# A change to a kernel

A Trainium2 kernel in Tile for eight cores. Each change is traced through the code before it is run; then its result is given, and at the end why.

## The inputs

From the reference program:

~~~python
kernel_name = 'mk_perceiver_d1_seqx_r2_7561ce'
~~~

The reference program's inputs, by name, type and shape, before any split over the cores:

~~~text
x: bfloat16 [2, 128, 512]
ctx_1024: bfloat16 [2, 2048, 512]
L0_xattn_Wq: bfloat16 [512, 512]
L0_xattn_bq: bfloat16 [512]
L0_xattn_Wk: bfloat16 [512, 512]
L0_xattn_bk: bfloat16 [512]
L0_xattn_Wv: bfloat16 [512, 512]
L0_xattn_bv: bfloat16 [512]
L0_xattn_Wo: bfloat16 [512, 512]
L0_xattn_bo: bfloat16 [512]
L0_attn_W_Q: bfloat16 [512, 512]
L0_attn_W_K: bfloat16 [512, 512]
L0_attn_W_V: bfloat16 [512, 512]
L0_ffn_W_r: bfloat16 [512, 512]
L0_ffn_W_k: bfloat16 [512, 512]
L0_ffn_W_v: bfloat16 [512, 512]
L0_ffn_mu_r: bfloat16 [512]
L0_ffn_mu_k: bfloat16 [512]
~~~

## The kernel

This version passes the check below.

~~~python
import numpy as np
import ml_dtypes
import concourse.bass as bass
import concourse.tile as tile
from concourse import mybir
ALU = mybir.AluOpType
ACT = mybir.ActivationFunctionType
AX = mybir.AxisListType
ET = mybir.EngineType
BF = mybir.dt.bfloat16
F32 = mybir.dt.float32
I32 = mybir.dt.int32
RG = [list(range(8))]
SCALE = float(1.0 / np.sqrt(32.0))
EPS = 1e-5
SAFE = 36.0
TW = ("L0_attn_W_Q", "L0_attn_W_K", "L0_attn_W_V", "L0_ffn_W_r", "L0_ffn_W_k", "L0_ffn_W_v")
VECS = ("L0_xattn_bq", "L0_xattn_bk", "L0_xattn_bv", "L0_xattn_bo", "L0_ffn_mu_r", "L0_ffn_mu_k")
def input_shard_spec():
    spec = {w: (("core_b", "hbm"), "core_a") for w in TW}
    spec["ctx_1024"] = ("core_a", ("core_b", "hbm"), None)
    return spec
def _const_tables():
    n = np.arange(128)
    ident = (n[:, None] == n[None, :]).astype(np.float32)
    b, j, p8 = n // 32, (n // 8) % 4, n % 8
    perm = (n[:, None] == (j * 32 + b * 8 + p8)[None, :]).astype(np.float32)
    negm = np.where(n[:, None] % 8 == n[None, :] % 8, 0.0, -30000.0).astype(np.float32)
    blk = (n[:, None] // 32 == np.arange(4)[None, :]).astype(np.float32)
    big = np.concatenate([ident, blk, perm, negm], axis=1).astype(ml_dtypes.bfloat16)
    hal = np.ones((8, 128, 1), np.float32)
    hal[0] = 0.0
    return big, hal
def kernel(tc, ins, outs):
    nc = tc.nc
    out = outs[0]
    big_np, hal_np = _const_tables()
    c_big = nc.inline_tensor(big_np, name="c_big")
    c_hal = nc.inline_tensor(hal_np, name="c_hal")
    with (
        tc.sbuf_pool(name="sb", bufs=1) as sb,
        tc.psum_pool(name="ps", bufs=1) as ps,
        tc.manual_schedule(),
    ):
        def two(tag, name):
            return ps.tile([128, 2, 512], F32, name=name, tag=tag)
        def one(tag, name, dt=F32):
            return ps.tile([128, 512] if dt == F32 else [128, 1024], dt, name=name, tag=tag)
        def tl(shape, name, dt=BF, **kw):
            return sb.tile(shape, dt, name=name, **kw)
        junk = tl([128, 512], "junk")
        nc.vector.memset(junk[:], 0.0)
        xb = tl([128, 512], "xb")
        ctxT = tl([128, 4, 512], "ctxT")
        wq = tl([128, 4, 512], "wq")
        wk = tl([128, 4, 512], "wk")
        wv = tl([128, 4, 512], "wv")
        wo = tl([128, 4, 512], "wo")
        w6 = tl([128, 6, 2, 128], "w6")
        veca = tl([8, 128], "veca")
        vecb = tl([16, 128], "vecb")
        ib = tl([128, 132], "ib")
        pn = tl([128, 256], "pn")
        hal = tl([128, 1], "hal", F32)
        xo = tl([32, 512], "xo")
        def w4(name, lo, hi):
            return ins[name].rearrange("(k p) f -> p k f", p=128)[:, :, lo:hi]
        nc.sync.dma_start_transpose(out=ctxT[:], in_=ins["ctx_1024"][0])
        pid_a = nc.scalar.partition_id()
        nc.scalar.dma_start(
            out=xb[:], in_=ins["x"][bass.ds(pid_a // 4, 1), :, :].rearrange("a q f -> q (a f)")
        )
        nc.scalar.dma_start(out=ib[:], in_=c_big[:, 0:132])
        nc.scalar.dma_start(out=wk[:, :, 256:512], in_=w4("L0_xattn_Wk", 256, 512))
        nc.scalar.preload_act_table_set("natural_log_exp_and_others")
        def vec_load(i):
            dst = veca[4 * i : 4 * i + 4, :] if i < 2 else vecb[4 * i - 8 : 4 * i - 4, :]
            nc.gpsimd.dma_start(out=dst, in_=ins[VECS[i]].rearrange("(a f) -> a f", a=4))
        nc.gpsimd.dma_start(out=wk[:, :, 0:256], in_=w4("L0_xattn_Wk", 0, 256))
        for i in (1, 0, 2, 3, 4, 5):
            vec_load(i)
        nc.gpsimd.dma_start(out=wq[:], in_=w4("L0_xattn_Wq", 0, 512))
        nc.gpsimd.dma_start(out=wv[:], in_=w4("L0_xattn_Wv", 0, 512))
        nc.gpsimd.dma_start(out=wo[:], in_=w4("L0_xattn_Wo", 0, 512))
        for i, w in enumerate(TW):
            nc.sync.dma_start_transpose(out=w6[:, i], in_=ins[w][:, :])
        pid_sp = nc.sync.partition_id()
        nc.sync.dma_start(out=pn[:], in_=c_big[:, 132:388])
        for a in range(2):
            nc.sync.dma_start(out=xo[16 * a : 16 * a + 16, :], in_=ins["x"][a, bass.ds(pid_sp * 16, 16), :])
        nc.sync.dma_start(out=hal[:], in_=c_hal[bass.ds(pid_sp, 1), :, :].rearrange("a p f -> p (a f)"))
        ident = ib[:, 0:128]
        blk = ib[:, 128:132]
        perm = pn[:, 0:128]
        negm = pn[:, 128:256]
        ones = tl([128, 128], "ones")
        onem = tl([128, 128], "onem")
        onec = tl([128, 1], "onec", F32)
        ism = tl([128, 32], "ism")
        nc.gpsimd.memset(ones[:], 1.0)
        nc.gpsimd.memset(onem[:], 1.0 / 512.0)
        nc.gpsimd.memset(onec[:], 1.0)
        mhalf = tl([128, 32], "mhalf", F32)
        nc.gpsimd.memset(mhalf[:], -0.5)
        epsc = tl([128, 1], "epsc", F32)
        nc.vector.memset(epsc[:], EPS)
        pid_v = nc.vector.partition_id()
        prev = (pid_v + 7) % 8
        wt = tl([128, 8, 12, 128], "wt")
        rcv = tl([128, 8, 128], "rcv")
        hrc = tl([128, 8, 10], "hrc")
        fin = tl([64, 8, 256], "fin")
        t = one("B0", "warm")
        for i in range(10):
            nc.tensor.matmul(t[:], lhsT=junk[:, 0:128], rhs=junk[:], start=True, stop=True)
        st = tl([128, 6], "st", F32)
        mv = tl([128, 2], "mv", F32)
        lv = tl([128, 1], "lv", F32)
        rs = tl([128, 1], "rs", F32)
        xn = tl([128, 512], "xn")
        vcol = tl([128, 24], "vcol", F32)
        bqs = tl([128, 4], "bqs", F32)
        bq, bk, bo = vcol[:, 0:4], vcol[:, 4:8], vcol[:, 12:16]
        kT = tl([128, 4, 512], "kT")
        qT = tl([128, 4, 128], "qT")
        qa = tl([128, 4, 128], "qa")
        xnT = tl([128, 4, 128], "xnT")
        kmx = tl([128, 4], "kmx", F32)
        kbl = tl([128, 4, 4], "kbl")
        viob = tl([128, 4], "viob")
        vjk = tl([128, 4, 4], "vjk")
        cnt = tl([128, 4], "cnt", F32)
        safe = tl([128, 4], "safe", F32)
        pts = [tl([128, 4, 4, 128], "pt%d" % g) for g in range(4)]
        v = tl([128, 4, 512], "v")
        snd = tl([128, 8, 2, 4, 16], "snd")
        hsnd = tl([128, 10], "hsnd")
        bvb = tl([128, 4], "bvb")
        mur, muk = vcol[:, 16:20], vcol[:, 20:24]
        omr = tl([128, 4], "omr", F32)
        omk = tl([128, 4], "omk", F32)
        kt_ = [two("P2", "k0")[:, 0], two("P0", "k1")[:, 0], two("P1", "k2")[:, 0], None]
        qt_ = {}
        vt_ = {}
        def kproj(m, lo=0, hi=4):
            for k in range(lo, hi):
                nc.tensor.matmul(
                    kt_[m],
                    lhsT=wk[:, k, m * 128 : (m + 1) * 128],
                    rhs=ctxT[:, k, :],
                    start=(k == 0),
                    stop=(k == 3),
                )
        def kevac(m, eng):
            if eng == "a":
                nc.scalar.activation(kT[:, m], kt_[m], ACT.Identity, bias=bk[:, m : m + 1])
            else:
                nc.vector.tensor_scalar(kT[:, m], kt_[m], bk[:, m : m + 1], None, ALU.add)
        def kmax(m):
            nc.vector.tensor_reduce(
                kmx[:, m : m + 1], kT[:, m], axis=AX.X, op=ALU.max, apply_absolute_value=True
            )
        def kblk(m):
            nc.vector.tensor_scalar(kbl[:, m], blk, kmx[:, m : m + 1], None, ALU.mult)
        def qproj(m):
            qt_[m] = one("B%d" % ((m + 1) % 2), "q%d" % m)
            for k in range(4):
                nc.tensor.matmul(
                    qt_[m][:, 0:128],
                    lhsT=wq[:, k, m * 128 : (m + 1) * 128],
                    rhs=xnT[:, k, :],
                    start=(k == 0),
                    stop=(k == 3),
                )
        def qevac_a(m):
            nc.scalar.activation(qT[:, m], qt_[m][:, 0:128], ACT.Identity, bias=bqs[:, m : m + 1], scale=SCALE)
        def qevac(m):
            nc.vector.tensor_scalar(qT[:, m], qt_[m][:, 0:128], bq[:, m : m + 1], SCALE, ALU.add, ALU.mult)
        def qabs2(m):
            nc.vector.scalar_tensor_tensor(qa[:, m], qT[:, m], -1.0, qT[:, m], ALU.mult, ALU.max)
        def bound(g):
            nc.tensor.matmul(
                tb[:, 4 * g : 4 * g + 4], lhsT=qa[:, g, :], rhs=kbl[:, g, :], start=True, stop=True
            )
        def viol(g, n=1):
            nc.vector.tensor_scalar(
                vjk[:, g : g + n],
                tb[:, 4 * g : 4 * g + 4 * n].rearrange("p (g j) -> p g j", j=4),
                SAFE,
                0.0,
                ALU.is_gt,
                ALU.max,
                accum_out=viob[:, g : g + 1],
            )
        def gate(g):
            nc.tensor.matmul(tb[:, 16 + g : 17 + g], lhsT=ones[:], rhs=viob[:, g : g + 1], start=True, stop=True)
        def safeg(g):
            nc.vector.tensor_scalar(safe[:, g : g + 1], tb[:, 16 + g : 17 + g], 0.5, None, ALU.is_lt)
        def scores(g, t, lo=0, hi=4):
            for kt in range(lo, hi):
                for j in range(4):
                    nc.tensor.matmul(
                        t[j // 2][:, j % 2, kt * 128 : (kt + 1) * 128],
                        lhsT=kT[32 * j : 32 * j + 32, g, kt * 128 : (kt + 1) * 128],
                        rhs=qT[32 * j : 32 * j + 32, g, :],
                        start=True,
                        stop=True,
                    )
        def scores_pair(g, i, t):
            for kt in range(4):
                for j in (2 * i, 2 * i + 1):
                    nc.tensor.matmul(
                        t[i][:, j % 2, kt * 128 : (kt + 1) * 128],
                        lhsT=kT[32 * j : 32 * j + 32, g, kt * 128 : (kt + 1) * 128],
                        rhs=qT[32 * j : 32 * j + 32, g, :],
                        start=True,
                        stop=True,
                    )
        def expo(g, i, t):
            nc.scalar.activation(
                pts[g][:, 2 * i : 2 * i + 2].rearrange("p j k q -> p j (k q)"),
                t[i][:],
                ACT.Exp,
                scale=safe[:, min(g, 2) : min(g, 2) + 1],
            )
        def vproj(s, lo=0, hi=4):
            if lo == 0:
                vt_[s] = one("B%d" % ((s + 1) % 2), "v%d" % s)
            for k in range(lo, hi):
                nc.tensor.matmul(
                    vt_[s][:],
                    lhsT=ctxT[:, k, s * 128 : (s + 1) * 128],
                    rhs=wv[:, k, :],
                    start=(k == 0),
                    stop=(k == 3),
                )
        def vevac(s):
            nc.vector.tensor_copy(v[:, s], vt_[s][:])
        def pv(g, z, dst):
            for kt in range(4):
                for j in range(4):
                    nc.tensor.matmul(
                        dst[32 * j : 32 * j + 32, :],
                        lhsT=ones[:, 0:32] if z else v[:, kt, g * 128 + 32 * j : g * 128 + 32 * j + 32],
                        rhs=pts[g][:, j, kt, :],
                        start=(kt == 0),
                        stop=(kt == 3),
                    )
        nc.vector.bn_stats(st[:], xb[:])
        nc.vector.bn_aggr(mv[:], st[:])
        nc.scalar.activation(lv[:], mv[:, 1:2], ACT.Ln, bias=epsc[:])
        nc.scalar.activation(rs[:], lv[:], ACT.Exp, scale=-0.5)
        kproj(0, 0, 3)
        t = one("B0", "pveca", BF)
        nc.tensor.transpose(t[:, 0:8], veca[:, :], ident[0:8, 0:8])
        kproj(0, 3, 4)
        nc.vector.tensor_copy(vcol[:, 0:8], t[:, 0:8])
        kproj(1)
        kevac(0, "v")
        nc.vector.tensor_scalar(xn[:], xb[:], mv[:, 0:1], rs[:], ALU.subtract, ALU.mult)
        kevac(1, "a")
        kmax(0)
        kblk(0)
        nc.vector.tensor_scalar(bqs[:], bq, SCALE, None, ALU.mult)
        kproj(2, 0, 2)
        t = one("B1", "pxt", BF)
        for k in range(4):
            nc.tensor.transpose(t[:, k * 128 : (k + 1) * 128], xn[:, k * 128 : (k + 1) * 128], ident)
        nc.scalar.copy(xnT[:].rearrange("p a b -> p (a b)"), t[:, 0:512])
        kmax(1)
        kblk(1)
        kproj(2, 2, 4)
        kt_[3] = one("B0", "k3")[:]
        kproj(3, 0, 1)
        qproj(0)
        kevac(2, "a")
        qevac_a(0)
        qabs2(0)
        kproj(3, 1, 4)
        kevac(3, "a")
        tb = two("P2", "tb")[:, 0]
        bound(0)
        viol(0)
        sA = (two("P0", "s0a"), two("P1", "s0b"))
        scores(0, sA, 0, 2)
        gate(0)
        scores(0, sA, 2, 4)
        safeg(0)
        expo(0, 0, sA)
        qproj(1)
        kmax(2)
        qevac(1)
        qabs2(1)
        qproj(2)
        qevac(2)
        qproj(3)
        expo(0, 1, sA)
        sB = [two("P0", "s1a"), None]
        scores_pair(1, 0, sB)
        bound(1)
        viol(1)
        vproj(0, 0, 1)
        gate(1)
        kblk(2)
        safeg(1)
        qabs2(2)
        expo(1, 0, sB)
        qevac(3)
        kmax(3)
        kblk(3)
        qabs2(3)
        vproj(0, 1, 2)
        sB[1] = two("P1", "s1b")
        scores_pair(1, 1, sB)
        expo(1, 1, sB)
        vproj(0, 2, 4)
        bound(2)
        bound(3)
        viol(2, 2)
        vproj(1, 0, 1)
        gate(2)
        safeg(2)
        sC = (two("P2", "s2a"), two("P0", "s2b"))
        vproj(1, 1, 2)
        scores(2, sC)
        expo(2, 0, sC)
        with tc.collective(
            replica_groups=RG, shared_outs=[wt[:], rcv[:], hrc[:], fin[:]], sems=5
        ) as cc:
            s_w0, s_a, s_w1, s_h, s_f = cc.sems
            def wbcast(h):
                inc = cc.remote_dma_broadcast_einops(
                    wt[:, :, 6 * h : 6 * h + 6, :],
                    w6[:, 3 * h : 3 * h + 3].rearrange("p w k d -> p (w k) d"),
                    remote_sem=(s_w0, s_w1)[h],
                    repeat="R p w f -> S p R w f",
                )
                cc.wait_inc((s_w0, s_w1)[h], inc, acquire=[wt[:, :, 6 * h : 6 * h + 6, :]])
            vevac(0)
            vproj(1, 2, 4)
            t = one("B1", "pvecb", BF)
            nc.tensor.transpose(t[:, 0:16], vecb[:, :], ident[0:16, 0:16])
            nc.vector.tensor_copy(vcol[:, 8:24], t[:, 0:16])
            vevac(1)
            expo(2, 1, sC)
            vproj(2)
            vevac(2)
            nc.vector.tensor_copy(bvb[:], vcol[:, 8:12])
            nc.vector.tensor_scalar(omk[:], muk, -1.0, 1.0, ALU.mult, ALU.add)
            nc.vector.tensor_scalar(omr[:], mur, -1.0, 1.0, ALU.mult, ALU.add)
            nc.vector.memset(hsnd[:, 9:10], 0.0)
            nc.vector.tensor_reduce(cnt[:, 0:1], safe[:, 0:3], axis=AX.X, op=ALU.min)
            nc.vector.tensor_scalar(omk[:], omk[:], hal[:], None, ALU.mult)
            nc.vector.tensor_scalar(omr[:], omr[:], hal[:], None, ALU.mult)
            nc.vector.tensor_scalar(hsnd[:, 8:9], cnt[:, 0:1], 0.5, None, ALU.is_lt)
            sA = (two("P1", "s3a"), two("P2", "s3b"))
            scores(3, sA)
            expo(3, 0, sA)
            expo(3, 1, sA)
            vproj(3)
            vevac(3)
            pvt = {0: one("B1", "pv0"), 1: one("B0", "pv1")}
            tp2 = two("P0", "tp2")
            pvt[2] = tp2[:, 0]
            def pvevac(g):
                nc.vector.tensor_copy(
                    snd[:, :, :, g, :], pvt[g][:, 0:256].rearrange("p (z s q) -> p s z q", z=2, s=8)
                )
            for g in (0, 1, 2):
                pv(g, 1, pvt[g][:, 128:256])
                pv(g, 0, pvt[g][:, 0:128])
                pvevac(g)
            pz3 = one("B1", "pz3")
            pv(3, 1, pz3[:, 0:128])
            nc.scalar.copy(snd[:, :, 1, 3, :], pz3[:, 0:128].rearrange("p (s q) -> p s q", s=8))
            pv(3, 0, tp2[:, 1, 0:128])
            nc.vector.tensor_copy(snd[:, :, 0, 3, :], tp2[:, 1, 0:128].rearrange("p (s q) -> p s q", s=8))
            def one(tag, name, dt=F32):
                if tag in ("B2", "T"):
                    return tp2[:, 0 if tag == "B2" else 1]
                return ps.tile([128, 512] if dt == F32 else [128, 1024], dt, name=name, tag=tag)
            wbcast(0)
            inc_a = cc.remote_dma_broadcast_einops(
                rcv[:],
                snd[:].rearrange("p s z g q -> p s (z g q)"),
                remote_sem=s_a,
                rearrange="R p S f -> S p R f",
            )
            cc.wait_inc(s_a, inc_a, acquire=[rcv[:]])
            wbcast(1)
            def wtl(w):
                return lambda k, m: wt[:, 4 * (k // 2) + m, 2 * w + k % 2, :]
            def mm44(dst, lhs, rhs, start, stop=True):
                for m in range(4):
                    for k in range(4):
                        nc.tensor.matmul(
                            dst[:, m * 32 : (m + 1) * 32],
                            lhsT=lhs(k, m),
                            rhs=rhs[:, k],
                            start=start and k == 0,
                            stop=stop and k == 3 and (start or m == 3),
                        )
            def woT(k, m):
                return wo[:, k, m * 128 : (m + 1) * 128]
            def qkv(dst, lhs, cols):
                lo, hi = cols
                for k in range(4):
                    for j in range(4):
                        nc.tensor.matmul(
                            dst[32 * j : 32 * j + 32, lo * 128 : hi * 128],
                            lhsT=lhs(k),
                            rhs=wt[:, 4 * (k // 2) : 4 * (k // 2) + 4, :, 32 * j : 32 * j + 32].rearrange(
                                "p m (w kk) d -> p kk w m d", kk=2
                            )[:, k % 2, lo:hi],
                            start=(k == 0),
                            stop=(k == 3),
                        )
            t = two("P1", "pbv")[:, 0]
            for m in range(4):
                for k in range(4):
                    nc.tensor.matmul(
                        t[:, m : m + 1], lhsT=woT(k, m), rhs=bvb[:, k : k + 1], start=(k == 0), stop=(k == 3)
                    )
            bsum = tl([128, 4], "bsum", F32)
            nc.vector.tensor_tensor(bsum[:], t[:, 0:4], bo, ALU.add)
            t = one("B0", "pxo", BF)
            for k in range(4):
                nc.tensor.transpose(t[:, k * 32 : (k + 1) * 32], xo[:, k * 128 : (k + 1) * 128], ident[0:32, 0:32])
            xpb = tl([128, 4, 32], "xpb", F32)
            nc.vector.tensor_tensor(
                xpb[:],
                t[:, 0:128].rearrange("p (a b) -> p a b", a=4),
                bsum[:].unsqueeze(2).to_broadcast([128, 4, 32]),
                ALU.add,
            )
            xhi = tl([128, 128], "xhi")
            xlo = tl([128, 128], "xlo")
            xpf = xpb[:].rearrange("p a b -> p (a b)")
            nc.vector.tensor_copy(xhi[:], xpf)
            nc.vector.tensor_tensor(xlo[:], xpf, xhi[:], ALU.subtract)
            res_t = one("B1", "res")
            res = res_t[:, 0:128]
            nc.tensor.matmul(res, lhsT=ident, rhs=xhi[:], start=True, stop=False)
            nc.tensor.matmul(res, lhsT=ident, rhs=xlo[:], start=False, stop=False)
            res2_t = one("B2", "res2")
            res2 = res2_t[:, 0:128]
            nc.tensor.matmul(res2, lhsT=ident, rhs=xhi[:], start=True, stop=False)
            nc.tensor.matmul(res2, lhsT=ident, rhs=xlo[:], start=False, stop=False)
            wsum = tl([128, 384], "wsum", F32)
            t = two("P2", "pws")
            qkv(t[:, 0], lambda k: ones[:, 0:32], (0, 3))
            nc.scalar.copy(wsum[:], t[:, 0, 0:384])
            for j in range(4):
                nc.gpsimd.tensor_copy(ism[32 * j : 32 * j + 32, :], ident[32 * j : 32 * j + 32, 32 * j : 32 * j + 32])
            rv = rcv[:].rearrange("p (a i) f -> p a i f", a=2)
            z1 = tl([128, 2, 2, 64], "z1")
            nc.vector.tensor_tensor(z1[:], rv[:, :, 0:2, 64:128], rv[:, :, 2:4, 64:128], ALU.add)
            z2 = tl([128, 2, 64], "z2", F32)
            nc.vector.tensor_tensor(z2[:], z1[:, :, 0], z1[:, :, 1], ALU.add)
            lz = tl([128, 128], "lz", F32)
            rz = tl([128, 128], "rz", F32)
            nc.scalar.activation(lz[:], z2[:].rearrange("p a f -> p (a f)"), ACT.Ln)
            nc.scalar.activation(rz[:], lz[:], ACT.Exp, scale=-1.0)
            o1 = tl([128, 2, 2, 64], "o1")
            nc.vector.tensor_tensor(o1[:], rv[:, :, 0:2, 0:64], rv[:, :, 2:4, 0:64], ALU.add)
            o2 = tl([128, 2, 64], "o2", F32)
            nc.vector.tensor_tensor(o2[:], o1[:, :, 0], o1[:, :, 1], ALU.add)
            atb = tl([128, 4, 32], "atb")
            nc.vector.tensor_tensor(
                atb[:].rearrange("p g (a q) -> p a g q", a=2),
                o2[:].rearrange("p a (g q) -> p a g q", g=4),
                rz[:].rearrange("p (a g q) -> p a g q", a=2, g=4),
                ALU.mult,
            )
            mm44(res, woT, atb, False)
            x1b = tl([128, 4, 32], "x1b")
            nc.vector.tensor_copy(x1b[:].rearrange("p a b -> p (a b)"), res)
            tst = one("T", "pst")
            for c in (0, 1):
                for k in range(4):
                    for j in range(4):
                        nc.tensor.matmul(
                            tst[32 * j : 32 * j + 32, 0:1] if c == 0 else tst[32 * j : 32 * j + 32, 32:64],
                            lhsT=x1b[:, k, :],
                            rhs=onem[:, 0:1] if c == 0 else x1b[:, k, :],
                            start=(k == 0),
                            stop=(k == 3),
                        )
            xl = lambda k: x1b[:, k, :]
            tK = one("B0", "pK")
            tQ = two("P2", "pQ")
            tV = two("P1", "pV")
            qkv(tK, xl, (1, 2))
            qkv(tQ[:, 0], xl, (0, 1))
            qkv(tV[:, 0], xl, (2, 3))
            nmean = tl([128, 1], "nmean", F32)
            nc.vector.tensor_scalar(nmean[:], tst[:, 0:1], -1.0, None, ALU.mult)
            gj = tl([128, 32], "gj", F32)
            esq = tl([128, 1], "esq", F32)
            nc.vector.scalar_tensor_tensor(
                gj[:], tst[:, 32:64], 1.0 / 512.0, ism[:], ALU.mult, ALU.mult, accum_out=esq[:]
            )
            var1 = tl([128, 1], "var1", F32)
            nc.vector.tensor_scalar(var1[:], tst[:, 0:1], nmean[:], esq[:], ALU.mult, ALU.add)
            lv1 = tl([128, 1], "lv1", F32)
            rs1 = tl([128, 1], "rs1", F32)
            nc.scalar.activation(lv1[:], var1[:], ACT.Ln, bias=epsc[:])
            nc.scalar.activation(rs1[:], lv1[:], ACT.Exp, scale=-0.5)
            kc = tl([128, 128], "kc", F32)
            krow = tl([128, 4, 32], "krow")
            nc.vector.scalar_tensor_tensor(
                kc[:], wsum[:, 128:256], nmean[:], tK[:, 128:256], ALU.mult, ALU.add
            )
            nc.vector.tensor_scalar(krow[:].rearrange("p a b -> p (a b)"), kc[:], rs1[:], None, ALU.mult)
            qc = tl([128, 4, 32], "qc", F32)
            nc.vector.scalar_tensor_tensor(
                qc[:].rearrange("p a b -> p (a b)"), wsum[:, 0:128], nmean[:], tQ[:, 0, 0:128], ALU.mult, ALU.add
            )
            qm = tl([128, 4], "qm", F32)
            nc.vector.tensor_reduce(qm[:], qc[:], axis=AX.X, op=ALU.max)
            qs = tl([128, 4, 32], "qs", F32)
            nc.vector.tensor_tensor(qs[:], qc[:], qm[:].unsqueeze(2).to_broadcast([128, 4, 32]), ALU.subtract)
            qe = tl([128, 4, 32], "qe", F32)
            nc.scalar.activation(qe[:], qs[:], ACT.Exp, scale=rs1[:])
            vrow = tl([128, 4, 32], "vrow")
            nc.vector.scalar_tensor_tensor(
                vrow[:].rearrange("p a b -> p (a b)"),
                wsum[:, 256:384],
                nmean[:],
                tV[:, 0, 256:384],
                ALU.mult,
                ALU.add,
            )
            tk = one("B0", "ptk")
            tvp = one("T", "ptv")
            for hq in range(4):
                for b in range(4):
                    nc.tensor.matmul(
                        tk[32 * b : 32 * b + 32, 32 * hq : 32 * hq + 32],
                        lhsT=krow[:, hq, :],
                        rhs=perm[:, 32 * b : 32 * b + 32],
                        start=True,
                        stop=True,
                    )
            mm44(res2, woT, atb, False, False)
            tkv = tk[:, 0:128].rearrange("p (h q) -> p h q", q=8)
            km = tl([128, 8], "km", F32)
            nc.vector.tensor_reduce(km[:], tkv.rearrange("p h q -> p q h"), axis=AX.X, op=ALU.max)
            ks = tl([128, 16, 8], "ks", F32)
            nc.vector.tensor_tensor(ks[:], tkv, km[:].unsqueeze(1).to_broadcast([128, 16, 8]), ALU.subtract)
            ke = tl([128, 16, 8], "ke")
            nc.scalar.activation(ke[:], ks[:], ACT.Exp)
            qsum = tl([128, 4], "qsum", F32)
            nc.vector.tensor_reduce(qsum[:], qe[:], axis=AX.X, op=ALU.add)
            qr = tl([128, 4], "qr", F32)
            nc.vector.reciprocal(qr[:], qsum[:])
            qn = tl([128, 4, 32], "qn")
            nc.vector.scalar_tensor_tensor(
                qn[:], qe[:], rs1[:], qr[:].unsqueeze(2).to_broadcast([128, 4, 32]), ALU.mult, ALU.mult
            )
            for b in range(4):
                for hq in range(4):
                    nc.tensor.matmul(
                        tvp[32 * hq : 32 * hq + 32, 32 * b : 32 * b + 32],
                        lhsT=perm[:, 32 * b : 32 * b + 32],
                        rhs=vrow[:, hq, :],
                        start=True,
                        stop=True,
                    )
            vb = tl([128, 4, 32], "vb")
            nc.scalar.copy(vb[:].rearrange("p a b -> p (a b)"), tvp[:, 0:128])
            tq = one("B1", "ptq")
            for hq in range(4):
                for b in range(4):
                    nc.tensor.matmul(
                        tq[32 * b : 32 * b + 32, 32 * hq : 32 * hq + 32],
                        lhsT=qn[:, hq, :],
                        rhs=perm[:, 32 * b : 32 * b + 32],
                        start=True,
                        stop=True,
                    )
            ta = [two("P%d" % (i + 1), "pa%d" % i) for i in range(2)]
            for b in range(4):
                nc.tensor.matmul(ta[b // 2][:, b % 2, 0:128], lhsT=ident, rhs=negm, start=True, stop=False)
            ksum = tl([128, 8], "ksum", F32)
            nc.vector.tensor_reduce(ksum[:], ke[:].rearrange("p h q -> p q h"), axis=AX.X, op=ALU.add)
            kr = tl([128, 8], "kr", F32)
            nc.vector.reciprocal(kr[:], ksum[:])
            qb = tl([128, 16, 8], "qb")
            nc.vector.tensor_tensor(
                qb[:],
                tq[:, 0:128].rearrange("p (h q) -> p h q", q=8),
                kr[:].unsqueeze(1).to_broadcast([128, 16, 8]),
                ALU.mult,
            )
            kef = ke[:].rearrange("p h q -> p (h q)")
            qbf = qb[:].rearrange("p h q -> p (h q)")
            for b in range(4):
                nc.tensor.matmul(
                    ta[b // 2][:, b % 2, 0:128],
                    lhsT=kef[32 * b : 32 * b + 32, :],
                    rhs=qbf[32 * b : 32 * b + 32, :],
                    start=False,
                    stop=True,
                )
            am = tl([128, 4, 128], "am")
            nc.vector.tensor_scalar(am[:, 0:2], ta[0][:, :, 0:128], 0.0, None, ALU.max)
            nc.scalar.activation(am[:, 2:4], ta[1][:, :, 0:128], ACT.Relu)
            for b in range(4):
                for j in range(4):
                    nc.tensor.matmul(
                        res2[32 * j : 32 * j + 32, :].rearrange("p (h b q) -> p b h q", h=4, b=4)[:, b],
                        lhsT=vb[:, b, :],
                        rhs=am[:, b].rearrange("p (h j q) -> p j h q", h=4, j=4)[:, j],
                        start=False,
                        stop=(b == 3),
                    )
            x2b = tl([128, 4, 32], "x2b")
            sq2 = tl([128, 4, 32], "sq2")
            nc.vector.tensor_copy(x2b[:].rearrange("p a b -> p (a b)"), res2)
            nc.scalar.activation(sq2[:].rearrange("p a b -> p (a b)"), res2, ACT.Square)
            tl2 = one("B0", "pl2")
            for o, src in ((0, x2b), (1, sq2)):
                for k in range(4):
                    nc.tensor.matmul(
                        tl2[:, 32 * o : 32 * o + 32],
                        lhsT=onem[:],
                        rhs=src[:, k, :],
                        start=(k == 0),
                        stop=(k == 3),
                    )
            ty = one("B1", "pty")
            nc.tensor.matmul(ty[0:64, 0:256], lhsT=ident[:, 0:64], rhs=junk[:, 0:256], start=True, stop=False)
            x2p = tl([128, 2, 2, 16, 2], "x2p")
            nc.gpsimd.tensor_copy(
                x2p[:].rearrange("p l a q h -> p h l a q"),
                x2b[:].rearrange("p (h l) (a q) -> p h l a q", h=2, a=2),
            )
            def rows(src, stop):
                for l in range(2):
                    for a in range(2):
                        nc.tensor.matmul(
                            ty[32 * a : 32 * a + 32, l * 128 : l * 128 + 128],
                            lhsT=src[:, l, a].rearrange("p q h -> p (q h)"),
                            rhs=ident,
                            start=False,
                            stop=(stop and l == 1),
                        )
            msq = tl([128, 32], "msq", F32)
            nc.scalar.activation(msq[:], tl2[:, 0:32], ACT.Square)
            var2 = tl([128, 32], "var2", F32)
            nc.vector.tensor_tensor(var2[:], tl2[:, 32:64], msq[:], ALU.subtract)
            lv2 = tl([128, 32], "lv2", F32)
            rs2 = tl([128, 32], "rs2")
            nc.scalar.activation(lv2[:], var2[:], ACT.Ln, bias=epsc[:])
            nc.scalar.activation(rs2[:], lv2[:], ACT.Exp, scale=-0.5)
            xc = tl([128, 4, 32], "xc")
            nc.vector.tensor_tensor(
                xc[:], x2b[:], tl2[:, 0:32].unsqueeze(1).to_broadcast([128, 4, 32]), ALU.subtract
            )
            mixed = {}
            for nm_, mu in (("r", mur), ("k", muk)):
                a_ = tl([128, 4, 32], "a" + nm_)
                b_ = tl([128, 4, 32], "b" + nm_)
                nc.vector.tensor_tensor(a_[:], xc[:], mu.unsqueeze(2).to_broadcast([128, 4, 32]), ALU.mult)
                mixed[nm_] = (a_, b_)
            nc.vector.tensor_tensor(
                hsnd[:, 0:8].rearrange("p (k a) -> p k a", a=2),
                xc[:].rearrange("p k (a q) -> p k a q", a=2)[:, :, :, 15],
                rs2[:].rearrange("p (a q) -> p a q", a=2)[:, :, 15].unsqueeze(1).to_broadcast([128, 4, 2]),
                ALU.mult,
            )
            inc_h = cc.remote_dma_broadcast_einops(hrc[:], hsnd[:], remote_sem=s_h, repeat="R p f -> S p R f")
            cc.wait_inc(s_h, inc_h, acquire=[hrc[:]])
            rb = rs2[:].unsqueeze(1).to_broadcast([128, 4, 32])
            xa = {}
            xp = {}
            for nm_ in ("r", "k"):
                a_, b_ = mixed[nm_]
                xa[nm_] = tl([128, 4, 32], "xa" + nm_)
                nc.vector.tensor_tensor(xa[nm_][:], a_[:], rb, ALU.mult)
            xs = tl([128, 4, 32], "xs")
            nc.vector.tensor_tensor(xs[:], xc[:], rb, ALU.mult)
            for nm_ in ("r", "k"):
                xp[nm_] = tl([128, 4, 2, 16], "xp" + nm_)
                nc.vector.tensor_tensor(
                    xp[nm_][:, :, :, 1:16],
                    xs[:].rearrange("p k (a q) -> p k a q", a=2)[:, :, :, 0:15],
                    xa[nm_][:].rearrange("p k (a q) -> p k a q", a=2)[:, :, :, 0:15],
                    ALU.subtract,
                )
            tr = two("P2", "pfr")
            tkf = two("P1", "pfk")
            tf = {1: tr[:, 0], 0: tkf[:, 0]}
            for i in range(2):
                nc.tensor.matmul(tf[i][:, 0:128], lhsT=ident, rhs=junk[:, 0:128], start=True, stop=False)
            mm44(tf[1], wtl(3), xa["r"], False, False)
            mm44(tf[0], wtl(4), xa["k"], False, False)
            hv = hrc[:, bass.ds(prev, 1), 0:8].rearrange("p r (k a) -> p (r k) a", a=2)
            for nm_, om in (("r", omr), ("k", omk)):
                nc.vector.tensor_tensor(
                    xp[nm_][:, :, :, 0], hv, om[:].unsqueeze(2).to_broadcast([128, 4, 2]), ALU.mult
                )
            def mm44b(dst, w, src):
                for m in range(4):
                    for k in range(4):
                        nc.tensor.matmul(
                            dst[:, m * 32 : (m + 1) * 32],
                            lhsT=wtl(w)(k, m),
                            rhs=src[:, k].rearrange("p a q -> p (a q)"),
                            start=False,
                            stop=(k == 3 and m == 3),
                        )
            mm44b(tf[1], 3, xp["r"])
            mm44b(tf[0], 4, xp["k"])
            eh = tl([128, 128], "eh", F32)
            nc.vector.tensor_scalar(eh[:], tf[1][:, 0:128], -43.0, None, ALU.max)
            krl = tl([128, 128], "krl")
            nc.scalar.activation(krl[:], tf[0][:, 0:128], ACT.Relu)
            ka = tl([128, 4, 32], "ka")
            nc.vector.tensor_tensor(ka[:].rearrange("p a b -> p (a b)"), krl[:], krl[:], ALU.mult)
            e1 = tl([128, 128], "e1", F32)
            e2 = tl([128, 128], "e2", F32)
            rg = tl([128, 128], "rg", F32)
            nc.scalar.activation(e1[:], eh[:], ACT.Exp, scale=-1.0)
            nc.scalar.activation(e2[:], e1[:], ACT.Ln, bias=onec[:])
            nc.scalar.activation(rg[:], e2[:], ACT.Exp, scale=-1.0)
            tv = one("T", "pfv")
            mm44(tv, wtl(5), ka, True)
            rows(x2p, False)
            yb = tl([128, 2, 2, 16, 2], "yb")
            nc.vector.tensor_tensor(
                yb[:].rearrange("p l a q h -> p h l a q"),
                tv[:, 0:128].rearrange("p (h l a q) -> p h l a q", h=2, l=2, a=2),
                rg[:].rearrange("p (h l a q) -> p h l a q", h=2, l=2, a=2),
                ALU.mult,
            )
            rows(yb, True)
            yo = tl([64, 256], "yo")
            nc.vector.tensor_copy(yo[:], ty[0:64, 0:256])
            inc_f = cc.remote_dma_broadcast_einops(fin[:], yo[:], remote_sem=s_f, repeat="R p f -> S p R f")
            cc.wait_inc(s_f, inc_f, acquire=[fin[:]])
        for a in range(2):
            (nc.sync, nc.scalar)[a].dma_start(
                out=out[a].rearrange("(r q) (h f) -> (q h) r f", q=16, h=2),
                in_=fin[32 * a : 32 * a + 32],
            )
~~~

## The check

Each version is built for the chip and then run in the instruction-level simulator with its race detector on. The run must end, and the outputs must be finite and agree with the reference within bounds. A version can fail by a data race, a semaphore race, a deadlock, NaN or inf, wrong values, a read of memory that it has not written, or a refusal by the build. The simulator fills memory that was never written with NaN and refuses most reads of bytes that still belong to an earlier tile. Tile gives a tile its slot at its first write; tiles of one tag take their slots in the order in which the code first writes them, while other ready work may be reordered; a deadlock over slots is found when the kernel is built.

## Change 1, to the kernel above

~~~diff
--- before.py
+++ after.py
@@ -42,8 +42,10 @@
         tc.psum_pool(name="ps", bufs=1) as ps,
         tc.manual_schedule(),
     ):
-        def two(tag, name):
-            return ps.tile([128, 2, 512], F32, name=name, tag=tag)
+        rot = [0]
+        def sbank(name):
+            rot[0] += 1
+            return ps.tile([128, 512], F32, name=name, tag="S%d" % ((rot[0] - 1) % 5))
         def one(tag, name, dt=F32):
             return ps.tile([128, 512] if dt == F32 else [128, 1024], dt, name=name, tag=tag)
         def tl(shape, name, dt=BF, **kw):
@@ -123,6 +125,7 @@
         bq, bk, bo = vcol[:, 0:4], vcol[:, 4:8], vcol[:, 12:16]
         kT = tl([128, 4, 512], "kT")
         qT = tl([128, 4, 128], "qT")
+        qr = tl([128, 4, 128], "qr")
         qa = tl([128, 4, 128], "qa")
         xnT = tl([128, 4, 128], "xnT")
         kmx = tl([128, 4], "kmx", F32)
@@ -139,13 +142,15 @@
         mur, muk = vcol[:, 16:20], vcol[:, 20:24]
         omr = tl([128, 4], "omr", F32)
         omk = tl([128, 4], "omk", F32)
-        kt_ = [two("P2", "k0")[:, 0], two("P0", "k1")[:, 0], two("P1", "k2")[:, 0], None]
+        kt_ = [sbank("k%d" % m) for m in range(4)]
+        tbl = []
         qt_ = {}
         vt_ = {}
+        sc = {}
         def kproj(m, lo=0, hi=4):
             for k in range(lo, hi):
                 nc.tensor.matmul(
-                    kt_[m],
+                    kt_[m][:],
                     lhsT=wk[:, k, m * 128 : (m + 1) * 128],
                     rhs=ctxT[:, k, :],
                     start=(k == 0),
@@ -153,9 +158,9 @@
                 )
         def kevac(m, eng):
             if eng == "a":
-                nc.scalar.activation(kT[:, m], kt_[m], ACT.Identity, bias=bk[:, m : m + 1])
+                nc.scalar.activation(kT[:, m], kt_[m][:], ACT.Identity, bias=bk[:, m : m + 1])
             else:
-                nc.vector.tensor_scalar(kT[:, m], kt_[m], bk[:, m : m + 1], None, ALU.add)
+                nc.vector.tensor_scalar(kT[:, m], kt_[m][:], bk[:, m : m + 1], None, ALU.add)
         def kmax(m):
             nc.vector.tensor_reduce(
                 kmx[:, m : m + 1], kT[:, m], axis=AX.X, op=ALU.max, apply_absolute_value=True
@@ -163,7 +168,10 @@
         def kblk(m):
             nc.vector.tensor_scalar(kbl[:, m], blk, kmx[:, m : m + 1], None, ALU.mult)
         def qproj(m):
-            qt_[m] = one("B%d" % ((m + 1) % 2), "q%d" % m)
+            if m < 3:
+                qt_[m] = one(("B2", "B1", "B2")[m], "q%d" % m)
+            else:
+                qt_[3] = qt_[2][:, 128:256]
             for k in range(4):
                 nc.tensor.matmul(
                     qt_[m][:, 0:128],
@@ -173,11 +181,15 @@
                     stop=(k == 3),
                 )
         def qevac_a(m):
-            nc.scalar.activation(qT[:, m], qt_[m][:, 0:128], ACT.Identity, bias=bqs[:, m : m + 1], scale=SCALE)
+            nc.scalar.activation(qr[:, m], qt_[m][:, 0:128], ACT.Identity, bias=bqs[:, m : m + 1], scale=SCALE)
         def qevac(m):
-            nc.vector.tensor_scalar(qT[:, m], qt_[m][:, 0:128], bq[:, m : m + 1], SCALE, ALU.add, ALU.mult)
-        def qabs2(m):
-            nc.vector.scalar_tensor_tensor(qa[:, m], qT[:, m], -1.0, qT[:, m], ALU.mult, ALU.max)
+            nc.vector.tensor_scalar(qr[:, m], qt_[m][:, 0:128], bq[:, m : m + 1], SCALE, ALU.add, ALU.mult)
+        def qabs2(m, n=1):
+            nc.vector.scalar_tensor_tensor(
+                qa[:, m : m + n], qr[:, m : m + n], -1.0, qr[:, m : m + n], ALU.mult, ALU.max
+            )
+        def qgate(m, n=1):
+            nc.vector.tensor_scalar(qT[:, m : m + n], qr[:, m : m + n], safe[:, m : m + 1], None, ALU.mult)
         def bound(g):
             nc.tensor.matmul(
                 tb[:, 4 * g : 4 * g + 4], lhsT=qa[:, g, :], rhs=kbl[:, g, :], start=True, stop=True
@@ -196,36 +208,29 @@
             nc.tensor.matmul(tb[:, 16 + g : 17 + g], lhsT=ones[:], rhs=viob[:, g : g + 1], start=True, stop=True)
         def safeg(g):
             nc.vector.tensor_scalar(safe[:, g : g + 1], tb[:, 16 + g : 17 + g], 0.5, None, ALU.is_lt)
-        def scores(g, t, lo=0, hi=4):
+        def scores(g, lo=0, hi=4):
+            if lo == 0:
+                sc[g] = [sbank("s%d%d" % (g, j)) for j in range(4)]
             for kt in range(lo, hi):
                 for j in range(4):
                     nc.tensor.matmul(
-                        t[j // 2][:, j % 2, kt * 128 : (kt + 1) * 128],
+                        sc[g][j][:, kt * 128 : (kt + 1) * 128],
                         lhsT=kT[32 * j : 32 * j + 32, g, kt * 128 : (kt + 1) * 128],
-                        rhs=qT[32 * j : 32 * j + 32, g, :],
+                        rhs=(qT if g else qr)[32 * j : 32 * j + 32, g, :],
                         start=True,
                         stop=True,
                     )
-        def scores_pair(g, i, t):
-            for kt in range(4):
-                for j in (2 * i, 2 * i + 1):
-                    nc.tensor.matmul(
-                        t[i][:, j % 2, kt * 128 : (kt + 1) * 128],
-                        lhsT=kT[32 * j : 32 * j + 32, g, kt * 128 : (kt + 1) * 128],
-                        rhs=qT[32 * j : 32 * j + 32, g, :],
-                        start=True,
-                        stop=True,
-                    )
-        def expo(g, i, t):
-            nc.scalar.activation(
-                pts[g][:, 2 * i : 2 * i + 2].rearrange("p j k q -> p j (k q)"),
-                t[i][:],
-                ACT.Exp,
-                scale=safe[:, min(g, 2) : min(g, 2) + 1],
-            )
+        def expo(g):
+            for j in range(4):
+                nc.scalar.activation(
+                    pts[g][:, j].rearrange("p k q -> p (k q)"),
+                    sc[g][j][:],
+                    ACT.Exp,
+                    scale=1.0 if g else safe[:, 0:1],
+                )
         def vproj(s, lo=0, hi=4):
             if lo == 0:
-                vt_[s] = one("B%d" % ((s + 1) % 2), "v%d" % s)
+                vt_[s] = one(("B1", "B2", "B0", "B1")[s], "v%d" % s)
             for k in range(lo, hi):
                 nc.tensor.matmul(
                     vt_[s][:],
@@ -270,7 +275,6 @@
         kmax(1)
         kblk(1)
         kproj(2, 2, 4)
-        kt_[3] = one("B0", "k3")[:]
         kproj(3, 0, 1)
         qproj(0)
         kevac(2, "a")
@@ -278,41 +282,35 @@
         qabs2(0)
         kproj(3, 1, 4)
         kevac(3, "a")
-        tb = two("P2", "tb")[:, 0]
+        tb = one("B0", "tb")
         bound(0)
         viol(0)
-        sA = (two("P0", "s0a"), two("P1", "s0b"))
-        scores(0, sA, 0, 2)
+        scores(0, 0, 2)
         gate(0)
-        scores(0, sA, 2, 4)
+        scores(0, 2, 4)
         safeg(0)
-        expo(0, 0, sA)
+        expo(0)
         qproj(1)
         kmax(2)
         qevac(1)
         qabs2(1)
         qproj(2)
+        qproj(3)
         qevac(2)
-        qproj(3)
-        expo(0, 1, sA)
-        sB = [two("P0", "s1a"), None]
-        scores_pair(1, 0, sB)
         bound(1)
         viol(1)
         vproj(0, 0, 1)
         gate(1)
+        qevac(3)
+        safeg(1)
+        qgate(1)
+        vproj(0, 1, 2)
+        scores(1)
+        expo(1)
+        kmax(3)
         kblk(2)
-        safeg(1)
-        qabs2(2)
-        expo(1, 0, sB)
-        qevac(3)
-        kmax(3)
         kblk(3)
-        qabs2(3)
-        vproj(0, 1, 2)
-        sB[1] = two("P1", "s1b")
-        scores_pair(1, 1, sB)
-        expo(1, 1, sB)
+        qabs2(2, 2)
         vproj(0, 2, 4)
         bound(2)
         bound(3)
@@ -320,10 +318,10 @@
         vproj(1, 0, 1)
         gate(2)
         safeg(2)
-        sC = (two("P2", "s2a"), two("P0", "s2b"))
+        qgate(2, 2)
         vproj(1, 1, 2)
-        scores(2, sC)
-        expo(2, 0, sC)
+        scores(2)
+        expo(2)
         with tc.collective(
             replica_groups=RG, shared_outs=[wt[:], rcv[:], hrc[:], fin[:]], sems=5
         ) as cc:
@@ -342,9 +340,10 @@
             nc.tensor.transpose(t[:, 0:16], vecb[:, :], ident[0:16, 0:16])
             nc.vector.tensor_copy(vcol[:, 8:24], t[:, 0:16])
             vevac(1)
-            expo(2, 1, sC)
             vproj(2)
             vevac(2)
+            scores(3)
+            expo(3)
             nc.vector.tensor_copy(bvb[:], vcol[:, 8:12])
             nc.vector.tensor_scalar(omk[:], muk, -1.0, 1.0, ALU.mult, ALU.add)
             nc.vector.tensor_scalar(omr[:], mur, -1.0, 1.0, ALU.mult, ALU.add)
@@ -353,15 +352,9 @@
             nc.vector.tensor_scalar(omk[:], omk[:], hal[:], None, ALU.mult)
             nc.vector.tensor_scalar(omr[:], omr[:], hal[:], None, ALU.mult)
             nc.vector.tensor_scalar(hsnd[:, 8:9], cnt[:, 0:1], 0.5, None, ALU.is_lt)
-            sA = (two("P1", "s3a"), two("P2", "s3b"))
-            scores(3, sA)
-            expo(3, 0, sA)
-            expo(3, 1, sA)
             vproj(3)
             vevac(3)
-            pvt = {0: one("B1", "pv0"), 1: one("B0", "pv1")}
-            tp2 = two("P0", "tp2")
-            pvt[2] = tp2[:, 0]
+            pvt = {0: one("B2", "pv0"), 1: one("B0", "pv1"), 2: sbank("pv2")}
             def pvevac(g):
                 nc.vector.tensor_copy(
                     snd[:, :, :, g, :], pvt[g][:, 0:256].rearrange("p (z s q) -> p s z q", z=2, s=8)
@@ -370,14 +363,14 @@
                 pv(g, 1, pvt[g][:, 128:256])
                 pv(g, 0, pvt[g][:, 0:128])
                 pvevac(g)
-            pz3 = one("B1", "pz3")
+            pz3 = sbank("pz3")
+            po3 = one("B1", "po3")
             pv(3, 1, pz3[:, 0:128])
             nc.scalar.copy(snd[:, :, 1, 3, :], pz3[:, 0:128].rearrange("p (s q) -> p s q", s=8))
-            pv(3, 0, tp2[:, 1, 0:128])
-            nc.vector.tensor_copy(snd[:, :, 0, 3, :], tp2[:, 1, 0:128].rearrange("p (s q) -> p s q", s=8))
+            pv(3, 0, po3[:, 0:128])
+            nc.vector.tensor_copy(snd[:, :, 0, 3, :], po3[:, 0:128].rearrange("p (s q) -> p s q", s=8))
             def one(tag, name, dt=F32):
-                if tag in ("B2", "T"):
-                    return tp2[:, 0 if tag == "B2" else 1]
+                tag = {"T": "S2", "P1": "S1", "P2": "S0"}.get(tag, tag)
                 return ps.tile([128, 512] if dt == F32 else [128, 1024], dt, name=name, tag=tag)
             wbcast(0)
             inc_a = cc.remote_dma_broadcast_einops(
@@ -415,7 +408,7 @@
                             start=(k == 0),
                             stop=(k == 3),
                         )
-            t = two("P1", "pbv")[:, 0]
+            t = one("P1", "pbv")
             for m in range(4):
                 for k in range(4):
                     nc.tensor.matmul(
@@ -447,9 +440,9 @@
             nc.tensor.matmul(res2, lhsT=ident, rhs=xhi[:], start=True, stop=False)
             nc.tensor.matmul(res2, lhsT=ident, rhs=xlo[:], start=False, stop=False)
             wsum = tl([128, 384], "wsum", F32)
-            t = two("P2", "pws")
-            qkv(t[:, 0], lambda k: ones[:, 0:32], (0, 3))
-            nc.scalar.copy(wsum[:], t[:, 0, 0:384])
+            t = one("P2", "pws")
+            qkv(t, lambda k: ones[:, 0:32], (0, 3))
+            nc.scalar.copy(wsum[:], t[:, 0:384])
             for j in range(4):
                 nc.gpsimd.tensor_copy(ism[32 * j : 32 * j + 32, :], ident[32 * j : 32 * j + 32, 32 * j : 32 * j + 32])
             rv = rcv[:].rearrange("p (a i) f -> p a i f", a=2)
@@ -488,11 +481,11 @@
                         )
             xl = lambda k: x1b[:, k, :]
             tK = one("B0", "pK")
-            tQ = two("P2", "pQ")
-            tV = two("P1", "pV")
+            tQ = one("P2", "pQ")
+            tV = one("P1", "pV")
             qkv(tK, xl, (1, 2))
-            qkv(tQ[:, 0], xl, (0, 1))
-            qkv(tV[:, 0], xl, (2, 3))
+            qkv(tQ, xl, (0, 1))
+            qkv(tV, xl, (2, 3))
             nmean = tl([128, 1], "nmean", F32)
             nc.vector.tensor_scalar(nmean[:], tst[:, 0:1], -1.0, None, ALU.mult)
             gj = tl([128, 32], "gj", F32)
@@ -514,7 +507,7 @@
             nc.vector.tensor_scalar(krow[:].rearrange("p a b -> p (a b)"), kc[:], rs1[:], None, ALU.mult)
             qc = tl([128, 4, 32], "qc", F32)
             nc.vector.scalar_tensor_tensor(
-                qc[:].rearrange("p a b -> p (a b)"), wsum[:, 0:128], nmean[:], tQ[:, 0, 0:128], ALU.mult, ALU.add
+                qc[:].rearrange("p a b -> p (a b)"), wsum[:, 0:128], nmean[:], tQ[:, 0:128], ALU.mult, ALU.add
             )
             qm = tl([128, 4], "qm", F32)
             nc.vector.tensor_reduce(qm[:], qc[:], axis=AX.X, op=ALU.max)
@@ -527,7 +520,7 @@
                 vrow[:].rearrange("p a b -> p (a b)"),
                 wsum[:, 256:384],
                 nmean[:],
-                tV[:, 0, 256:384],
+                tV[:, 256:384],
                 ALU.mult,
                 ALU.add,
             )
@@ -579,9 +572,11 @@
                         start=True,
                         stop=True,
                     )
-            ta = [two("P%d" % (i + 1), "pa%d" % i) for i in range(2)]
-            for b in range(4):
-                nc.tensor.matmul(ta[b // 2][:, b % 2, 0:128], lhsT=ident, rhs=negm, start=True, stop=False)
+            ta = [one("P%d" % (i + 1), "pa%d" % i)[:, 0:256].rearrange("p (b f) -> p b f", b=2) for i in range(2)]
+            for i in range(2):
+                nc.tensor.matmul(
+                    ta[i], lhsT=ident, rhs=negm.unsqueeze(1).to_broadcast([128, 2, 128]), start=True, stop=False
+                )
             ksum = tl([128, 8], "ksum", F32)
             nc.vector.tensor_reduce(ksum[:], ke[:].rearrange("p h q -> p q h"), axis=AX.X, op=ALU.add)
             kr = tl([128, 8], "kr", F32)
@@ -597,15 +592,15 @@
             qbf = qb[:].rearrange("p h q -> p (h q)")
             for b in range(4):
                 nc.tensor.matmul(
-                    ta[b // 2][:, b % 2, 0:128],
+                    ta[b // 2][:, b % 2],
                     lhsT=kef[32 * b : 32 * b + 32, :],
                     rhs=qbf[32 * b : 32 * b + 32, :],
                     start=False,
                     stop=True,
                 )
             am = tl([128, 4, 128], "am")
-            nc.vector.tensor_scalar(am[:, 0:2], ta[0][:, :, 0:128], 0.0, None, ALU.max)
-            nc.scalar.activation(am[:, 2:4], ta[1][:, :, 0:128], ACT.Relu)
+            nc.vector.tensor_scalar(am[:, 0:2], ta[0], 0.0, None, ALU.max)
+            nc.scalar.activation(am[:, 2:4], ta[1], ACT.Relu)
             for b in range(4):
                 for j in range(4):
                     nc.tensor.matmul(
@@ -689,9 +684,9 @@
                     xa[nm_][:].rearrange("p k (a q) -> p k a q", a=2)[:, :, :, 0:15],
                     ALU.subtract,
                 )
-            tr = two("P2", "pfr")
-            tkf = two("P1", "pfk")
-            tf = {1: tr[:, 0], 0: tkf[:, 0]}
+            tr = one("P2", "pfr")
+            tkf = one("P1", "pfk")
+            tf = {1: tr, 0: tkf}
             for i in range(2):
                 nc.tensor.matmul(tf[i][:, 0:128], lhsT=ident, rhs=junk[:, 0:128], start=True, stop=False)
             mm44(tf[1], wtl(3), xa["r"], False, False)
~~~

### Trace

1. Hunks in order.
   - `two` goes; `sbank` rotates one-bank tiles over tags `S0`..`S4`.
   - SBUF tile `qr` [128,4,128] bf16 is added.
   - `kt_` becomes four `sbank` tiles.
   - `qproj`: tags B2, B1, B2; q3 is columns 128:256 of q2's tile.
   - `qevac` writes `qr`; `qabs2` takes n; `qgate` writes `qT`.
   - `scores` uses four `sbank` tiles per group; `expo` makes four calls, with scale 1.0 for g>0.
   - `vproj` tags become B1, B2, B0, B1.
   - `k3`'s B0 line goes; `tb` moves to B0; the call order of groups 1 to 3 changes.
   - pv0 B2, pv1 B0, pv2 and pz3 `sbank`, po3 B1; `one` maps T, P1, P2 to S2, S1, S0.
   - pbv, pws, pQ, pV, pfr, pfk become one-bank tiles.
   - `ta` becomes two one-bank tiles holding two 128-column blocks each; the `negm` matmul is widened to 256 columns.

2. Bank count: S0..S4 and B0..B2 make 8 tags, each with a [128,512] fp32 or [128,1024] bf16 tile of 2 KiB. PSUM has 8 banks of 2 KiB per partition, so the space is exactly filled and fits.

3. Rotation by hand: k0..k3 take S0..S3. `scores(0)` takes S4,S0,S1,S2; `scores(1)` S3,S4,S0,S1; `scores(2)` S2,S3,S4,S0; `scores(3)` S1,S2,S3,S4; pv2 S0; pz3 S1. Can a first write wait on a read coded later? s01 needs `kevac(0, "v")`, s02 `kevac(1, "a")`, s03 `kevac(2, "a")`, s10 `kevac(3, "a")`: all coded earlier. s11 in S4 needs the first `expo(0)` call; s20 in S2 needs the last one; s30 in S1 needs `expo(1)`'s last. pv2 follows `expo(2)`, pz3 follows `expo(3)`. No cycle forms.

4. B tags. B0: warm, pveca, tb, v2, pv1. `tb` is last read at `safeg(2)`, before `vproj(2)`. B1: pxt, q1, v0, pvecb, v3, po3; v0 is evacuated before pvecb, and pvecb is copied to `vcol` before v3. B2: q0, q2, v1, pv0; `qevac(3)` precedes `vproj(1, 0, 1)`, and `vevac(1)` precedes pv0. All close.

5. q2 and q3 share a bank: does q3's `start=True` hurt q2? The four q2 matmuls end in order before q3 starts, and the Trainium skill's PSUM page says that first_mm clears bits, not data. Columns 0:128 survive until `qevac(2)`.

6. Who writes what the new reads take? `qgate(1)` reads `qr[:, 1]` from `qevac(1)` and `safe[:, 1:2]` from `safeg(1)`, both earlier. `qgate(2, 2)` reads `qr[:, 2:4]` from `qevac(2)` and `qevac(3)`, and `safe[:, 2:3]`, which `viol(2, 2)` forms over both groups. `qabs2(2, 2)` precedes `bound(2)`; `kblk(2)` and `kblk(3)` follow their `kmax`. Group 0 scores read `qr` directly, so unwritten `qT[:, 0]` is never read. Values agree: multiplying q by 0 or 1 before the scores gives the same exponent as `scale=safe`.

7. The name `qr` appears again as `qr = tl([128, 4], "qr", F32)`. Is a helper left with the wrong tile? `scores`, `qabs2` and `qgate` are last called before that rebinding. If both share a tag, the slot is sized to the larger, and the first tile's readers finish earlier in the code. Closed.

8. Late tags. S1: pz3, pbv, pV, pa0, pfk. S0: pv2, pws, pQ, pa1, pfr. S2: s31, pst, ptv, pfv. pa0 follows `vrow`'s read of tV; pa1 follows `qc`'s read of tQ; ptv follows `var1`'s read of tst. `res2` keeps B2 alone to the end of its reads; `ty` keeps B1. Closed.

9. Row tiles in `scores`: K=32 operands start at partitions 32j, and each j writes its own bank `sc[g][j]`. For kt=0 in `scores(0)`: j=0 goes to S4, j=1 to S0, j=2 to S1, j=3 to S2. No two row tiles meet in a bank within a group, and across groups `expo` stands between. Closed.

10. `ta`. The widened `negm` matmul: 256 columns, K=128, start=True; it covers both blocks. The broadcast rhs is a plain zero-step free dimension, within the 512-column limit.

11. The accumulating loop: `ta[b // 2][:, b % 2]`, `lhsT=kef[32 * b : 32 * b + 32, :]`, `rhs=qbf[32 * b : 32 * b + 32, :]`. b=0: row tile at 0, S1 bytes 0 to 511. b=1: row tile at 32, S1 bytes 512 to 1023. b=2: row tile 64, S0 bytes 0 to 511. b=3: row tile 96, S0 bytes 512 to 1023. Before the change `[:, b % 2, 0:128]` indexed [128,2,512] fp32, so each b had its own 2 KiB bank. Does anything separate b=0 from b=1 now? They are neighbours on the TensorE queue, write all 128 partitions (M=128), and no wait stands between. The skill's TensorE page says matmuls of different row groups run concurrently, starting about 4 ns apart; its PSUM page says that different row tiles cannot access one bank at the same time, that software must order them, and that doing so raises PSUM_COLLISION. Disjoint columns do not help, because the conflict is by bank and quadrant. Tile gives two TensorE instructions queue order only, which does not cover row tiles. The suspicion stands, for (0,1) and for (2,3).

12. Remaining: `am` reads `ta[0]` and `ta[1]` as [128,2,128], matching. tf, tQ, tV and pws indices drop one dimension consistently. No `two` call remains.

13. Forecast: tags, slots, values and first writes hold; the one fault is the pair of adjacent K=32 matmuls from different row tiles into one bank in the `ta` loop, met on every schedule. The race detector should report a PSUM bank conflict there.

Verdict before the run: it fails with a data race (chance of passing: 6 in 100).

### Result

The version failed with a data race.

~~~text
concourse.bass_interp.WorkerRaceCondition: Worker process crashed during simulation: 1 (exit code 1), 2 (exit code 1), 3 (exit code 1), 4 (exit code 1), 5 (exit code 1), 6 (exit code 1), 7 (exit code 1), 8 (exit code 1)
Worker 1 raised bass_rust.PsumBankConflict: PSUM bank conflict (core 0): PE WRITE(pa0_850) and the earlier PE WRITE(pa0_850) both use PSUM bank 2, partitions 0-31, and nothing orders them: the earlier instruction is PE instruction #932 and engine PE is only synchronized with PE instructions through #926. PSUM collision: two Tensor Engine matmuls from different row tiles (stationary operands at SBUF partitions 0 and 32, tiling mode 32x128) write the same PSUM bank quadrant (partitions 0-127 and 0-127) without ordering. The PE array runs different row tiles of one tiling mode concurrently; on tr [cut]
Prior Instruction I-860 :  PE Matmult wait:S[DVE_88]>=74 out=[dt.float32@pa0_850_set:[[512, 128], [1, 128]]] in=[dt.bfloat16@qb_858_set:[[128, 32], [1, 128]], dt.bfloat16@ke_807_set:[[128, 32], [1, 128]]] start_tensor_calc=False stop_tensor_calc=True tile_size=(32, 128) tile_position=(0, 0) ldweights=False  layer=timed_kernel
Current Instruction I-861 :  PE Matmult out=[dt.float32@pa0_850_set+128:[[512, 128], [1, 128]]] in=[dt.bfloat16@qb_858_set+4096:[[128, 32], [1, 128]], dt.bfloat16@ke_807_set+4096:[[128, 32], [1, 128]]] start_tensor_calc=False stop_tensor_calc=True tile_size=(32, 128) tile_position=(32, 0) ldweights=False  update:S[PE_88]+=4 layer=timed_kernel
Prior Instruction Traceback:
File "kernel.py", line 594, in kernel
nc.tensor.matmul(
Current Instruction Traceback:
File "kernel.py", line 594, in kernel
~~~

## Trying a fix

Step 11 found this fault. The message's pa0_850 in bank 2 is `ta[0]`; I-860 is b=0 at row tile 0 and I-861 is b=1 at row tile 32, unordered. `ta[1]` repeats it for b=2 and b=3, so each b needs its own bank.

~~~diff
--- before.py
+++ after.py
@@ -573,9 +573,7 @@
                         stop=True,
                     )
-            ta = [one("P%d" % (i + 1), "pa%d" % i)[:, 0:256].rearrange("p (b f) -> p b f", b=2) for i in range(2)]
-            for i in range(2):
-                nc.tensor.matmul(
-                    ta[i], lhsT=ident, rhs=negm.unsqueeze(1).to_broadcast([128, 2, 128]), start=True, stop=False
-                )
+            ta = [one(tag, "pa%d" % i)[:, 0:128] for i, tag in enumerate(("P1", "P2", "S3", "S4"))]
+            for b in range(4):
+                nc.tensor.matmul(ta[b], lhsT=ident, rhs=negm, start=True, stop=False)
             ksum = tl([128, 8], "ksum", F32)
             nc.vector.tensor_reduce(ksum[:], ke[:].rearrange("p h q -> p q h"), axis=AX.X, op=ALU.add)
@@ -593,5 +591,5 @@
             for b in range(4):
                 nc.tensor.matmul(
-                    ta[b // 2][:, b % 2],
+                    ta[b],
                     lhsT=kef[32 * b : 32 * b + 32, :],
                     rhs=qbf[32 * b : 32 * b + 32, :],
@@ -600,6 +598,8 @@
                 )
             am = tl([128, 4, 128], "am")
-            nc.vector.tensor_scalar(am[:, 0:2], ta[0], 0.0, None, ALU.max)
-            nc.scalar.activation(am[:, 2:4], ta[1], ACT.Relu)
+            for b in range(2):
+                nc.vector.tensor_scalar(am[:, b], ta[b], 0.0, None, ALU.max)
+            for b in range(2, 4):
+                nc.scalar.activation(am[:, b], ta[b], ACT.Relu)
             for b in range(4):
                 for j in range(4):
~~~

The four row tiles now write S1, S0, S3 and S4, one bank each. S3 and S4 were last used by `scores(3)` and read by `expo(3)`, coded far earlier, so no slot cycle arises. PSUM still has eight one-bank tags. Each tile gets its own `start=True` mask write, and `am` keeps its layout. The remaining risk is a later fault that the crash hid, in the tail's reused tags; their order looks sound. Chance of passing: 91 in 100.

The patched version passed the check.

The run confirms that four separate banks for `ta` clear the conflict; the patched version was not run on a chip. The patch cures the fault for both pairs and puts no wait between the row tiles. The sentence before the run that each b needs its own bank is too strict for the row-tile rule, since that rule also allows an ordering wait between the two row tiles of a bank. The patch gives up a part of the change: the two packed `ta` tiles with their widened `negm` matmul. The two joint `am` reads, which the kernel had before the change too, become four. Its three hunks were tested only together.

## Why change 1 failed

The deciding rule is on the Trainium skill's PSUM page: TensorE writes from different row tiles of one tiling mode may not meet in one bank and quadrant, and software must order them; disjoint columns do not help. Before the change the `two` tiles, [128, 2, 512] in fp32, gave each b its own bank.

The fault is real on a chip too: the page measured error 1004 for such writes at 4 or more fp32 columns, and here there are 128. This kernel was not run on a chip.

The trace in hindsight. The forecast before the run was right, and step 11 decided it. The run of the failing version stopped at the pair (0,1), so it does not show the pair (2,3) that the step also named; that one rests on the same code and rule.

Step 5 is false in "The four q2 matmuls end in order before q3 starts": the TensorE page lets one matmul's drain overlap the next one's fill, and fixes only that they start and complete in program order. That order is enough, so its finding stands. Step 6 is loose where it says that `viol(2, 2)` forms `safe[:, 2:3]`: `viol(2, 2)` writes `viob[:, 2:3]` over both groups, `gate(2)` sums it and `safeg(2)` writes `safe[:, 2:3]`; all of these precede `qgate(2, 2)`, so its finding stands too.

Recounting the rotation in step 3 gives the same tags, with pv2 in S0 and pz3 in S1. The pass of the patched version, which keeps the rotation and the shared q2 and q3 bank, settles those doubts for the simulator.

To carry over. When PSUM tiles are shrunk or packed, list for each run of neighbouring matmuls that use only part of the array's rows, such as those with K of 32, the start partition of the operands and the bank and partitions of the output. Where two different row tiles of one tiling mode write the same 32-partition quadrant, they need different banks, or a wait or an explicit drain between them, even at disjoint columns.
